# A change to a kernel

A Trainium2 kernel in raw Bass. Each change is traced through the code before it is run; then its result is given, and at the end why.

## The inputs

The reference program's inputs, by name, type and shape:

~~~text
x: float32 [8, 128, 128]
cond_1024: float32 [8, 128]
fside_Bx1x1024x16_0: float32 [8, 1, 128, 16]
L0_cond_router_W: float32 [256, 8]
L0_cond_router_bias: float32 [8]
L0_cond_w1: float32 [128, 256]
L0_cond_w3: float32 [128, 256]
L0_cond_w2: float32 [256, 128]
L0_cond_W1e: float32 [8, 128, 128]
L0_cond_W2e: float32 [8, 128, 128]
L0_ffn_router_w: float32 [8, 128]
L0_ffn_w1: float32 [128, 1536]
L0_ffn_w2: float32 [1536, 128]
L1_cond_W_z: float32 [128, 128]
L1_cond_U_z: float32 [128, 128]
L1_cond_C_z: float32 [128, 128]
L1_cond_b_z: float32 [128]
L1_cond_W_r: float32 [128, 128]
L1_cond_U_r: float32 [128, 128]
L1_cond_C_r: float32 [128, 128]
L1_cond_b_r: float32 [128]
L1_cond_W: float32 [128, 128]
L1_cond_U: float32 [128, 128]
L1_cond_C: float32 [128, 128]
L1_cond_b: float32 [128]
L1_ffn_W1: float32 [8, 128, 512]
L1_ffn_b1: float32 [8, 512]
L1_ffn_W2: float32 [8, 512, 128]
L1_ffn_b2: float32 [8, 128]
L1_ffn_gate_w: float32 [128, 8]
L1_ffn_gate_b: float32 [8]
L1_ffn_temperature: float32 []
L2_cond_W: float32 [128, 128]
L2_cond_fc_bias: float32 [128]
L2_ffn_gate_w: float32 [128, 8]
L2_ffn_gate_b: float32 [8]
L2_ffn_w1: float32 [8, 128, 512]
L2_ffn_b1: float32 [8, 512]
L2_ffn_w2: float32 [8, 512, 128]
L2_ffn_b2: float32 [8, 128]
L3_cond_Wx: float32 [128, 128]
L3_cond_Wh: float32 [128, 128]
L3_cond_b: float32 [128]
L3_ffn_P_w: float32 [64, 128]
L3_ffn_U1: float32 [12, 64]
L3_ffn_U2: float32 [12, 64]
L3_ffn_U3: float32 [12, 64]
L3_ffn_W1: float32 [12, 512, 128]
L3_ffn_W2: float32 [12, 128, 512]
L3_ffn_b2: float32 [12, 128]
~~~

## The kernel

This version passes the check below. Parts that the changes do not touch are left out, as marked.

~~~python
from contextlib import ExitStack
import concourse.bass as bass
from concourse import mybir
F32 = mybir.dt.float32
F32R = mybir.dt.float32r
ALU = mybir.AluOpType
ACT = mybir.ActivationFunctionType
AX = mybir.AxisListType
P = 128
B, T, D = 8, 128, 128
CT = 32
CHUNKS = T // CT
N = CT * B
TILES = N // P
E = 8
E3 = 12
NR3 = 3
F = 512
Q = F // P
R = 16
DA = 64
LU = E * Q // 2
RSQRT2 = 0.5 ** 0.5
L0_EARLY = "C0 C1 C2 C3 F0 F1 F2 F3 F4 F5 C4 C5".split()
L0_LATE = "C0 C1 C2 C3 F0 F1 C4 C5 F2 F3 F4 F5".split()
L0_UNITS = [("C", i, 0) for i in range(6)]
for k in range(1, CHUNKS):
    for u in L0_LATE if k == CHUNKS - 1 else L0_EARLY:
# ... lines 29 to 41 stand in the diff
    UNITS += layer_units("B", k, 0, LU - HOLD if k < CHUNKS - 1 else LU)
SLOTS = len(UNITS) + 2
AT = {u: n for n, u in enumerate(UNITS)}
# ... lines 45 to 51 stand in the diff
    return u[0] in "CF" and u[:2] != ("C", 0) or u[0] in "AB" and u[1] % 2 == 1
DOWNS = [n for n, u in enumerate(UNITS) if fills_y(u)]
# ... lines 54 to 62 stand in the diff
def x_early(n):
    stream, i, k = unit(n)
    return [("logits0", k)] if (stream, i) == ("A", 0) else [("logits1", k)] if (stream, i) == ("B", 0) else []
def x_mid(n):
    names = [(name, unit(n - lag)[2]) for name, lag, place in (
# ... lines 68 to 88 left out
def at(start, n):
    return slice(start, start + n)
def made_by_act(n):
    return sum(stream in "FAB" or stream == "C" and i > 1 for stream, i, c in UNITS[:n + 1])
class OwnOrder:
    def __init__(self, engine, sem):
        self.engine, self.sem, self.n = engine, sem, 0
# ... lines 96 to 99 left out
def adaln_ffn_program(nc, a, out):
    with ExitStack() as ctx:
        def sb(name, shape, dtype=F32, scope=ctx):
            return scope.enter_context(nc.sbuf_tensor(name, shape, dtype))
# ... lines 104 to 107 left out
        def sem(name):
            return ctx.enter_context(nc.semaphore(name))
        ident = sb("ident", [P, P])
# ... lines 111 to 128 left out
        inv_temp = sb("inv_temp", [P, 1])
# ... lines 130 to 136 left out
        xT = h3[:, B:]
# ... lines 138 to 143 left out
        c0 = (l2_in, sb("c0_odd", [P, N]))
        l1_x, l2_x = parts("l1_x", [P, N]), parts("l2_x", [P, N])
        gated = sb("gated", [P, 4, 512])
        acc_a = sb("acc_a", [P, TILES, D])
        acc_b = sb("acc_b", [P, TILES, D])
# ... lines 149 to 154 left out
        NG = TILES * NR3 * E3
        l3_cmp_a = sb("l3_cmp_a", [P, NG * E3])
        with ExitStack() as raw:
            stage = sb("stage", [P, E3 * F], scope=raw)
        l3_up_lo = sb("l3_up_lo", [P, E3, F], F32R)
        l3_up = (sb("l3_up_hi", [P, E3, F], F32R), l3_up_lo)
# ... lines 161 to 179 left out
        with ExitStack() as early:
            l0_up = sb("l0_up", [P, E, P], scope=early)
            l0_dn = sb("l0_dn", [P, E, D], scope=early)
            l0_w13 = sb("l0_w13", [P, 2, 2 * P], scope=early)
# ... lines 184 to 188 left out
            l0f_up = sb("l0f_up", [P, 12 * P], scope=early)
# ... lines 190 to 205 left out
        up, dn = ((l1_up_hi, l1_up_lo), (l2_up_hi, l2_up_lo)), (l1_dn, l2_dn)
# ... lines 207 to 214 left out
        gap = sb("gap", [P, NG])
        table = sb("table", [P, 1])
        comb = sb("comb", [P, NG])
        comb_x = sb("comb_x", [P, T * B // P * E])
        comb_a = sb("comb_a", [P, TILES * E])
        comb_b = sb("comb_b", [P, TILES * E])
        mix2 = sb("mix2", [P, TILES, E3])
        top = sb("top", [P, E])
        den = sb("den", [P, E])
        okay = sb("okay", [P, E])
        combT_a = sb("combT_a", [P, N])
        combT_b = sb("combT_b", [P, N])
        pair_w = sb("pair_w", [P, 4 * D], F32R)
        U = [psum("U0"), psum("U1")]
        Y = [psum("Y0"), psum("Y1")]
# ... lines 230 to 232 left out
        consts = sem("consts")
        ld_first, ld_l0f = sem("ld_first"), sem("ld_l0f")
        ld_x, ld_small, ld_l0, ld_gru = sem("ld_x"), sem("ld_small"), sem("ld_l0"), sem("ld_gru")
        ld_l1, ld_l2, ld_w1, ld_w2 = sem("ld_l1"), sem("ld_l2"), sem("ld_w1"), sem("ld_w2")
        u_full, u_free = sem("u_full"), sem("u_free")
        y_full, y_free = sem("y_full"), sem("y_free")
        m_full, m_free = sem("m_full"), sem("m_free")
# ... lines 240 to 251 stand in the diff
        scaled_hi, scaled_all = sem("scaled_hi"), sem("scaled_all")
        l3_hid_hi, l3_hid_all = sem("l3_hid_hi"), sem("l3_hid_all")
        relu_done = sem("relu_done")
        rnn_pre, rnn_h = sem("rnn_pre"), sem("rnn_h")
        l3_consts, l3_ready, out_done = sem("l3_consts"), sem("l3_ready"), sem("out_done")
        dve_own, pool_own = sem("dve_own"), sem("pool_own")
# ... lines 258 to 299 left out
        def _(sp):
# ... lines 301 to 327 left out
        def _(pool):
# ... lines 329 to 380 left out
        def _(sc):
# ... lines 382 to 389 left out
            def gru_gates_of(step):
                sc.wait_ge(gru_zr, 2 * step + 1)
                nc.scalar.activation(zr_s[:, 1, :], HH[:, at(step % CT * B, B)], ACT.Tanh, scale=0.5).then_inc(gru_gates, 1)
                sc.wait_ge(gru_zr, 2 * step + 2)
                nc.scalar.activation(zr_s[:, 0, :], ZR[:, at(step % CT * B, B)], ACT.Tanh, scale=0.5).then_inc(gru_gates, 1)
            def gru_cand_of(step):
                sc.wait_ge(gru_hh, step + 1)
                nc.scalar.activation(cand[:, :], HH[:, at(N + step % CT * B, B)], ACT.Tanh).then_inc(gru_cand, 1)
# ... lines 398 to 401 left out
            def hidden(n):
# ... lines 403 to 405 left out
                sc.wait_ge(u_full, U_X + n + 1)
                if (stream, i) == ("C", 0):
                    nc.scalar.activation(act[:, :], U[n % 2][:, :], ACT.Tanh, scale=0.5).then_inc(e_full, 1)
                elif stream == "C":
# ... lines 410 to 417 stand in the diff
                        last = nc.scalar.activation(gated[:, n % 4, h * N:(h + 1) * N], U[n % 2][:, h * N:(h + 1) * N],
                                                    ACT.Gelu, bias=b1T[:, col:col + 1])
                    last.then_inc(ga_full, 1)
            def square_l0(n):
                stream, i, k = unit(n)
                if stream == "F":
                    sc.wait_ge(relu_done, k * 6 + i + 1)
                    nc.scalar.activation(gated[:, n % 4, :], relu[:, i % 2, :], ACT.Square).then_inc(ga_full, 1)
            def sigmoid_l0(n):
                if unit(n - 5)[:2] == ("C", 5):
                    sc.wait_ge(m_free, m_of("logits", unit(n - 5)[2]) + 1)
                    nc.scalar.activation(sig_a[:, 0:TILES * E], score[:, 0:TILES * E], ACT.Sigmoid).then_inc(l0_sig, 1)
            def softmax_tanh(count, n):
                sc.wait_ge(soft_gap, count)
# ... lines 432 to 438 left out
            def l2_input(n):
                if unit(n - 4)[:2] == ("A", LU - 1):
                    k = unit(n - 4)[2]
                    sc.wait_ge(pre_full, k + 1)
                    nc.scalar.activation(l2_in[:, :], bank_of("zp", k)[:, 0:N], ACT.Gelu).then_inc(l2_gelu, 1)
            def up_high(n):
                for l in range(2):
                    if n not in UP_HI_SLOTS[l]:
                        continue
                    e = UP_HI_SLOTS[l].index(n)
                    if e == 0:
                        sc.wait_ge((ld_l1, ld_l2)[l], 16 * L12_LOADS)
                        if l == 1:
                            sc.wait_ge(y_full, DOWNS.index(AT["C", 5, CHUNKS - 1]) + 1)
                    nc.scalar.activation(up[l][0][:, e, :], (l1_up_raw, l2_up_raw)[l][:, e, :], ACT.Copy).then_inc(up_hi, 1)
            def l3_high(n):
                if n in W1_SLOTS:
                    e = W1_SLOTS.index(n)
                    sc.wait_ge(m_full, m_of("up", e) + 1)
                    nc.scalar.activation(l3_up[0][:, e, :], bank_of("up", e)[:, :], ACT.Copy).then_inc(w1_hi, 1)
                if 0 <= n - W2_SLOT < E3:
                    e = n - W2_SLOT
# ... lines 461 to 488 stand in the diff
                                     ACT.Copy).then_inc(scaled_hi, 1)
            def idle(*_):
                pass
            def l3(c, step, route_next):
                for half in range(2):
# ... lines 494 to 497 left out
                    sc.wait_ge(u_full, U0_L3 + c * 2 + half + 1)
                    sc.wait_ge(y_full, Y0_L3 + c * Y_L3)
                    nc.scalar.activation(gated[:, half, :], U[half][:, :], ACT.Gelu).then_inc(l3_hid, 1)
                    sc.wait_ge(l3_hid, 2 * c + half + 1)
                    nc.scalar.activation(hid3[0][:, half, :], gated[:, half, :], ACT.Copy).then_inc(l3_hid_hi, 1)
# ... lines 503 to 509 left out
        def _(dve):
            own = OwnOrder(dve, dve_own)
            v = nc.vector
            def tt(out, in0, in1, op):
                return v.tensor_tensor(out=out, in0=in0, in1=in1, op=op)
            def ts(out, in0, s1, op0, s2=None, op1=None):
                if op1 is None:
                    return v.tensor_scalar(out, in0, s1, None, op0)
                return v.tensor_scalar(out, in0, s1, s2, op0, op1)
            def stt(out, in0, scalar, in1, op0, op1):
                return v.scalar_tensor_tensor(out=out, in0=in0, scalar=scalar, in1=in1, op0=op0, op1=op1)
# ... lines 521 to 524 left out
            def by_tile(bank):
                return bank[:, 0:TILES * D].rearrange("p (i d) -> p i d", i=TILES)
# ... lines 527 to 560 left out
            def gru_reset(step):
                h = h_of(step - 1)
                dve.wait_ge(gru_gates, 2 * step + 1)
                if step:
                    dve.wait_ge(gru_h, step)
                stt(rh[:, :], zr_s[:, 1, :], 1.0, h, ALU.add, ALU.mult).then_inc(gru_rh, 1)
                dve.wait_ge(gru_gates, 2 * step + 2)
                own(stt(zh[:, :], zr_s[:, 0, :], 1.0, h, ALU.add, ALU.mult))
                own(stt(keep[:, :], zh[:, :], -0.5, h, ALU.mult, ALU.add))
            def gru_update(step):
                dve.wait_ge(gru_cand, step + 1)
                own(stt(fresh[:, :], zr_s[:, 0, :], 1.0, cand[:, :], ALU.add, ALU.mult))
                stt(h_of(step), fresh[:, :], 0.5, keep[:, :], ALU.mult, ALU.add).then_inc(gru_h, 1)
            def split_l1(step):
                if step % CT not in (CT // 2 + 4, CT - 1):
                    return
                half = step % CT == CT - 1
                if half:
                    dve.wait_ge(gru_h, step + 1)
                src = h_gru[:, at(step // CT % 2 * N + half * (N // 2), N // 2)]
                cols = at(half * (N // 2), N // 2)
                own(v.tensor_copy(l1_x[0][:, cols], src))
                tt(l1_x[1][:, cols], src, l1_x[0][:, cols], ALU.subtract).then_inc(l1_split, 1)
# ... lines 584 to 600 left out
            tt(grp(score, GX, E), grp(M[1], GX, E), okay[:, :].unsqueeze(1).to_broadcast([P, GX, E]), ALU.add).then_inc(m_free, 1)
            def route_c():
                dve.wait_ge(l0_sig, 1)
                own(tt(grp(gap, GX, E), grp(sig_a, GX, E), bc[:, 0:E].unsqueeze(1).to_broadcast([P, GX, E]), ALU.add))
                top_mask(gap, GX, E, 2, (relu[:, 0, :], relu[:, 1, :]))
                own(tt(comb_x[:, :], sig_a[:, 0:SX], mask[:, 0:SX], ALU.mult))
                own(v.tensor_reduce(out=den[:, 0:GX], in_=grp(comb_x, GX, E), axis=AX.X, op=ALU.add))
                own(ts(okay[:, 0:GX], den[:, 0:GX], 1e-9, ALU.is_gt))
                own(ts(den[:, 0:GX], den[:, 0:GX], 1e-9, ALU.add))
                own(v.reciprocal(den[:, 0:GX], den[:, 0:GX]))
                own(tt(den[:, 0:GX], den[:, 0:GX], okay[:, 0:GX], ALU.mult))
                own(tt(grp(comb_x, GX, E), grp(comb_x, GX, E), over(den, GX, E), ALU.mult))
# ... lines 613 to 634 stand in the diff
                rank_compare(sig_a, TILES, E, (cmp_a, cmp_b))
            def f_router_weights():
                own(tt(comb_b[:, :], sig_a[:, 0:S], mask[:, 0:S], ALU.mult))
                own(v.tensor_reduce(out=den[:, 0:TILES], in_=grp(comb_b, TILES, E), axis=AX.X, op=ALU.add))
                own(ts(den[:, 0:TILES], den[:, 0:TILES], 1e-20, ALU.add))
                own(v.reciprocal(den[:, 0:TILES], den[:, 0:TILES]))
                own(tt(grp(comb_b, TILES, E), grp(comb_b, TILES, E), over(den, TILES, E), ALU.mult))
            PAIR = [((i * 2 + e2) * D, e2, i) for e2 in range(2) for i in range(TILES)]
            def finish(n):
                stream, i, k = unit(n)
                if (stream, i) == ("C", 0):
                    dve.wait_ge(e_full, k + 1)
                    stt(silu[:, :], act[:, :], 1.0, U[n % 2][:, :], ALU.add, ALU.mult).then_inc(silu_done, 1)
                if (stream, i) == ("C", 1):
# ... lines 649 to 677 stand in the diff
            def later_set_up():
                m = taken("mid", 0)
                v.tensor_copy(l2_uT[:, :], m[:, 0:P])
                v.tensor_copy(l2_wT[:, :], m[:, P:2 * P]).then_inc(m_free, 1)
                m = taken("mid", 1)
                tt(pair_bias[:, 0:3 * D], pair_bias[:, 0:3 * D], m[0:40, 0:3 * D], ALU.add).then_inc(m_free, 1)
                own(tt(pair_bias[:, 3 * D:], pair_bias[:, 3 * D:], cond_pair[:, :], ALU.add))
                dve.wait_ge(m_free, m_of("mid", 1) + 1)
# ... lines 686 to 691 left out
                v.tensor_copy(l3_uT[:, :], m[0:DA, 256:256 + NR3 * E3]).then_inc(m_free, 1)
                dve.wait_ge(ld_gru, 16 * GRU_LOADS)
                ts(gru_u[:, 2, :], gru_u[:, 2, :], 0.5, ALU.mult).then_inc(set_up, 1)
            def take_sums(n):
                if n == MID_SLOT + 1:
# ... lines 697 to 717 stand in the diff
                        e = UP_HI_SLOTS[l].index(n - 1)
                        dve.wait_ge(up_hi, l * E + e + 1)
                        tt(up[l][1][:, e, :], (l1_up_raw, l2_up_raw)[l][:, e, :], up[l][0][:, e, :],
                           ALU.subtract).then_inc(up_split, 1)
            def route_f(n):
                for back in (6, 7, 8):
                    stream, i, k = unit(n - back)
                    if (stream, i) == ("C", 5):
                        if back == 6:
                            f_router_compare(k + 1)
                        elif back == 7:
                            rank_mask_top(TILES, E, 2, (cmp_a, cmp_b))
                        else:
                            f_router_weights()
            def add_layer(n):
                stream, i, k = unit(n)
                if stream and stream in "AB" and i % 2 == 1:
                    j, e = DOWNS.index(n), i // 2
# ... lines 736 to 742 stand in the diff
                   bc[:, (1 + l) * E:(2 + l) * E].unsqueeze(1).to_broadcast([P, TILES, E]), ALU.add).then_inc(m_free, 1)
                dve.wait_ge(m_free, m_of(f"logits{l}", k) + 1)
                if l == 0:
                    own(ts(score[:, 0:S], score[:, 0:S], inv_temp[:, 0:1], ALU.mult))
                softmax_gaps(TILES, E)
            def layer_sums(n):
                stream, i, k = unit(n - 3)
                if (stream, i) == ("A", LU - 1):
                    x = x1[:, at(k * N, N)]
                    tt(x, x, taken("sum0", k)[:, 0:N], ALU.add).then_inc(m_free, 1)
                    tt(z1m[:, :].rearrange("p (t b) -> p t b", b=B), taken("zp", k)[:, N:].rearrange("p (t b) -> p t b", b=B),
                       rank_mask[:, 0:B].unsqueeze(1).to_broadcast([P, CT, B]), ALU.mult).then_inc(z_scaled, 1)
                if (stream, i) == ("B", LU - 1):
                    tt(x3[:, at(k * N, N)], x1[:, at(k * N, N)], taken("sum1", k)[:, 0:N], ALU.add).then_inc(m_free, 1)
# ... lines 757 to 804 left out
            def taken_late(n):
# ... lines 806 to 811 left out
                if 0 <= n - W2_SLOT < E3:
                    e = n - W2_SLOT
                    dve.wait_ge(w2_hi, e + 1)
                    hi, lo = [half[:, e, :, :].rearrange("p q d -> p (q d)") for half in l3_dn]
                    tt(lo, bank_of("down", e)[:, :], hi, ALU.subtract).then_inc(m_free, 1)
            def l3_first(n):
# ... lines 818 to 822 left out
                if n == L3_SCORE + 3:
                    l3_mask()
# ... lines 825 to 857 stand in the diff
                dve.wait_ge(b_full, c * (E3 // 2) + j + 1)
                bank = (HH, U[1])[j % 2]
                done = c * (E3 // 2) + j
                dve.wait_ge(scaled_all, done - 1 - E3 // 4)
                tt(weighted[:, j % 2, :].rearrange("p (e n) -> p e n", e=2), bank[:, :].rearrange("p (e n) -> p e n", e=2),
                   l3_in.unsqueeze(1).to_broadcast([P, 2, N]), ALU.mult).then_inc(b_free, 1)
# ... lines 864 to 867 left out
            def l3_scale_first(j):
# ... lines 869 to 872 left out
                tt(l3_weighted[:, j % 2, :].rearrange("p (e n) -> p e n", e=2), bank[:, :].rearrange("p (e n) -> p e n", e=2),
                   l3_in.unsqueeze(1).to_broadcast([P, 2, N]), ALU.mult).then_inc(b_free, 1)
# ... lines 875 to 884 left out
            def l3(c, route_next):
# ... lines 886 to 904 left out
                for i in range(TILES):
                    for g in range(E3 // 4):
                        j = i * (E3 // 4) + g
                        dve.wait_ge(y_full, y0 + j + 1)
                        for e4 in range(4):
                            e = 4 * g + e4
                            ins = stt(acc_a[:, i, :], Y[j % 2][:, e4 * D:(e4 + 1) * D], mix2[:, i, e:e + 1], acc_a[:, i, :],
# ... lines 912 to 922 left out
        def _(pe):
            def mm(out, lhsT, rhs, start=True, stop=True, shared=False):
                return nc.tensor.matmul(out, lhsT, rhs, start=start, stop=stop, skip_group_check=shared)
            def mm3(out, lhsT, rhs, first, last):
                mm(out, lhsT[0], rhs[0], first, False)
                mm(out, lhsT[1], rhs[0], False, False)
                return mm(out, lhsT[0], rhs[1], False, last)
# ... lines 930 to 956 left out
            def later_set_up():
                pe.wait_ge(ld_small, 16 * SMALL)
                m = bank("mid", 0)
                nc.tensor.transpose(m[:, 0:P], l2_v[:, :], ident[:, :])
                nc.tensor.transpose(m[:, P:2 * P], l2_w_in[:, :], ident[:, :]).then_inc(m_full, 1)
                m = bank("mid", 1)
                pe.wait_ge(set_up, 2)
                mm(m[0:40, 0:3 * D], cond_tok[:, 0:40], gru_c[:, :]).then_inc(m_full, 1)
                m = bank("mid", 2)
                mm(m[:, 0:2 * E * Q], b1_in[:, :], ident[0:2 * E * Q, 0:2 * E * Q])
                mm(m[:, 128:128 + DA], l3_p_in[:, :], ident[0:DA, 0:DA])
                mm(m[0:DA, 256:256 + NR3 * E3], l3_u_in[:, :], ident[0:NR3 * E3, 0:NR3 * E3]).then_inc(m_full, 1)
# ... lines 969 to 972 left out
            def gru_gates_of(step):
                if step == 0:
                    pe.wait_ge(set_up, 3)
                else:
                    pe.wait_ge(gru_h, step)
                if step % CT == 0:
                    pe.wait_ge(m_free, m_of("f", step // CT) + 1)
                    gru_inputs(step // CT)
                h = h_gru[:, at((step - 1) % (2 * CT) * B, B)]
                for g in (1, 0):
                    mm((ZR, HH)[g][:, at(step % CT * B, B)], gru_u[:, g, :], h, False, False, True).then_inc(gru_zr, 1)
            def gru_cand_of(step):
                pe.wait_ge(gru_rh, step + 1)
                mm(HH[:, at(N + step % CT * B, B)], gru_u[:, 2, :], rh[:, :], False, False, True).then_inc(gru_hh, 1)
            def rnn_inputs(c):
                if c:
                    pe.wait_ge(rnn_h, c * CT)
                mm(ZR[:, 0:N], rnn_w[:, 0, :], x3[:, at(c * N, N)], True, False, True)
            def rnn_step(step):
                if step:
                    pe.wait_ge(rnn_h, step)
                mm(ZR[:, at(step % CT * B, B)], rnn_w[:, 1, :], h3[:, at(step * B, B)], False, False, True).then_inc(rnn_pre, 1)
            def wait_hidden(n):
                stream, i, k = unit(n)
                if (stream, i) == ("C", 0):
# ... lines 998 to 1011 stand in the diff
                    pe.wait_ge(ld_l0f, 16 * L0F_LOADS)
                if (stream, i) == ("F", 0):
                    pe.wait_ge(m_free, m_of("c", k) + 1)
                if (stream, i) == ("A", 0):
                    pe.wait_ge(l1_split, 2 * (k + 1))
                if (stream, i) == ("B", 0):
                    pe.wait_ge(m_free, m_of("zp", k) + 1)
                if stream in "AB" and k == 0 and i % 2 == 0:
# ... lines 1020 to 1045 stand in the diff
                j = DOWNS.index(last_half)
                if t == 0:
                    pe.wait_ge(ga_full, made_by_act(last_half))
                    pe.wait_ge(y_free, j - 1)
                    if (e, k) == (0, 0):
                        pe.wait_ge((ld_l1, ld_l2)[stream == "B"], 16 * L12_LOADS)
                for q in range(Q):
                    hid = gated[:, (last_half - 1 + q // 2) % 4, at((q % 2) * N + t * P, P)]
# ... lines 1054 to 1072 stand in the diff
                            last = mm(y[:, t * D:(t + 1) * D], hid, l0_w2[:, h, :], h == 0, h == 1)
                        elif stream == "C":
                            last = mm(y[:, (2 * t + h) * D:(2 * t + h + 1) * D], hid, l0_dn[:, 2 * (i - 2) + h, :])
                        elif i < 2:
# ... lines 1077 to 1083 stand in the diff
                    return
                if stream == "A":
                    pe.wait_ge(gru_h, (k + 1) * CT)
                    m, x = bank("logits0", k), h_gru[:, at(k % 2 * N, N)]
                else:
                    pe.wait_ge(m_free, m_of("zp", k) + 1)
                    m, x = bank("logits1", k), l2_in
                for t, xt in enumerate(tiles(x)):
                    last = mm(m[:, t * E:(t + 1) * E], xt, gate_w[:, int(stream == "B"), :])
                last.then_inc(m_full, 1)
# ... lines 1094 to 1100 stand in the diff
                    transpose_tiles(bank("f", k), acc_b)
                stream, i, k = unit(n - 5)
                if (stream, i) == ("C", 5):
                    pe.wait_ge(m_free, m_of("c", k) + 1)
# ... lines 1105 to 1108 left out
            def layer_sum(n):
# ... lines 1110 to 1114 left out
                pe.wait_ge(m_free, m_of(f"w{l}", k) + 1)
                mm(m[:, 0:N], b2[l][:, :], (combT_a, combT_b)[l][:, :], True, False, True)
                pe.wait_ge(y_free, DOWNS.index(n - 3) + 1)
# ... lines 1118 to 1125 left out
            def l2_inner(n):
                if unit(n - 3)[:2] == ("A", LU - 1):
# ... lines 1128 to 1130 left out
                    pe.wait_ge(m_free, m_of("sum0", k) + 1)
                    mm(m[:, 0:N], l2_wT[:, :], x, False, False, True)
                    mm(m[:, N:], l2_v[:, :], x, False, True, True).then_inc(m_full, 1)
            def comb_transposed(n):
                for l, stream in enumerate("AB"):
                    if unit(n - 6)[:2] == (stream, 0):
# ... lines 1137 to 1139 left out
                        for t in range(TILES):
                            last = mm(m[0:E, t * P:(t + 1) * P], (comb_a, comb_b)[l][:, t * E:(t + 1) * E], ident[:, :])
                        last.then_inc(m_full, 1)
# ... lines 1143 to 1148 stand in the diff
                                                   stage[:, e * F + q * P:e * F + (q + 1) * P], ident[:, :])
                    last.then_inc(m_full, 1)
            def transpose_w2(n):
# ... lines 1152 to 1188 left out
            def l3_first(n):
                if n == L3_ADDR:
                    l3_address(0, m_of("addr", 0), bank_of("addr", 0))
                if n == L3_SCORE:
# ... lines 1193 to 1205 stand in the diff
                        rnn_inputs(step // CT)
                    rnn_step(step)
                sums_l0(n)
                layer_sum(n)
# ... lines 1210 to 1227 stand in the diff
                if j == 1:
                    layer_sum(len(UNITS) + 2)
            def l3(c, step, route_next):
# ... lines 1231 to 1309 left out
~~~

## The check

Each version is built for the chip and then run in the instruction-level simulator with its race detector on. The run must end, and the outputs must be finite and agree with the reference within bounds. A version can fail by a data race, a semaphore race, a deadlock, NaN or inf, wrong values, a read of memory that it has not written, or a refusal by the build. The simulator fills memory that was never written with NaN and refuses most reads of bytes that still belong to an earlier tile.

## Change 1, to the kernel above

~~~diff
--- before.py
+++ after.py
@@ -29,13 +29,11 @@
         L0_UNITS += [(u[0], int(u[1]), k if u[0] == "C" else k - 1)]
 L0_UNITS += [("F", i, CHUNKS - 1) for i in range(6)]
 HOLD = 4
-TAKES = 8
 MID_SLOT = 7
-W1_EARLY = E3 - TAKES
 GRU_SLOT = L0_UNITS.index(("F", 5, 0)) + 5
 def layer_units(stream, k, first=0, last=LU):
     return [(stream, i, k) for i in range(first, last)]
-UNITS = L0_UNITS[:-HOLD] + [("W", W1_EARLY + i, 0) for i in range(TAKES)] + layer_units("A", 0) + L0_UNITS[-HOLD:]
+UNITS = L0_UNITS[:-HOLD] + layer_units("A", 0) + L0_UNITS[-HOLD:]
 UNITS += layer_units("B", 0, 0, LU - HOLD)
 for k in range(1, CHUNKS):
     UNITS += layer_units("A", k) + layer_units("B", k - 1, LU - HOLD)
@@ -45,7 +43,7 @@
 A_START = AT["A", 0, 0]
 C3 = AT["A", 0, CHUNKS - 1]
 UP_HI_SLOTS = [8 + e for e in range(E)], [A_START + 4 + 2 * e for e in range(E)]
-W1_SLOTS = [AT["A", 2 * e + 1, 1] for e in range(W1_EARLY)]
+W1_SLOTS = [AT["A", e + 1, CHUNKS - 1] for e in range(E3)]
 def unit(n):
     return UNITS[n] if 0 <= n < len(UNITS) else ("", 0, 0)
 def fills_y(u):
@@ -54,9 +52,12 @@
 def gru_steps(n):
     if n >= A_START:
         return [n - A_START + CT] if n - A_START < (CHUNKS - 1) * CT else []
-    if n < GRU_SLOT:
-        return []
-    return [n - GRU_SLOT]
+    return []
+def beat(n, quarter):
+    g = 4 * (n - GRU_SLOT) + quarter
+    if not GRU_SLOT <= n < A_START or g // 3 >= CT or g % 3 == 2:
+        return None, None
+    return (g // 3, None) if g % 3 == 0 else (None, g // 3)
 def rnn_steps(n):
     return [2 * (n - C3), 2 * (n - C3) + 1] if C3 <= n < C3 + CT else []
 L3_ADDR, L3_SCORE, L3_DW, W2_SLOT = [AT["B", i, CHUNKS - 1] for i in (1, 5, 12, 3)]
@@ -240,12 +241,12 @@
         e_full, ga_full, gd_full = sem("e_full"), sem("ga_full"), sem("gd_full")
         l3_hid = sem("l3_hid")
         set_up = sem("set_up")
-        acc_third, l0_sig, silu_done = sem("acc_third"), sem("l0_sig"), sem("silu_done")
+        l0_sig, silu_done = sem("l0_sig"), sem("silu_done")
         gru_zr, gru_gates, gru_rh = sem("gru_zr"), sem("gru_gates"), sem("gru_rh")
         gru_hh, gru_cand, gru_h = sem("gru_hh"), sem("gru_cand"), sem("gru_h")
         l1_split, z_scaled, pre_full, l2_gelu = sem("l1_split"), sem("z_scaled"), sem("pre_full"), sem("l2_gelu")
         up_hi, up_split = sem("up_hi"), sem("up_split")
-        w1_hi, w1_split, w2_hi = sem("w1_hi"), sem("w1_split"), sem("w2_hi")
+        w1_hi, w2_hi = sem("w1_hi"), sem("w2_hi")
         zeros, scaled_odd = sem("zeros"), sem("scaled_odd")
         soft_gap, soft_tanh, comb_ready = sem("soft_gap"), sem("soft_tanh"), sem("comb_ready")
         b_full, b_free = sem("b_full"), sem("b_free")
@@ -410,8 +411,6 @@
                     nc.scalar.activation(gated[:, n % 4, :], U[n % 2][:, :], ACT.Gelu).then_inc(ga_full, 1)
                 elif stream == "F":
                     nc.scalar.activation(relu[:, i % 2, :], U[n % 2][:, :], ACT.Relu).then_inc(relu_done, 1)
-                elif stream == "W":
-                    nc.scalar.activation(l3_up[0][:, i, :], U[n % 2][:, :], ACT.Copy).then_inc(w1_hi, 1)
                 else:
                     for h in range(2):
                         col = (stream == "B") * E * Q + 2 * i + h
@@ -461,28 +460,36 @@
                     sc.wait_ge(m_full, m_of("down", e) + 1)
                     nc.scalar.activation(l3_dn[0][:, e, :, :].rearrange("p q d -> p (q d)"), bank_of("down", e)[:, :],
                                          ACT.Copy).then_inc(w2_hi, 1)
-            for n in range(SLOTS):
+            for n in range(A_START):
+                for quarter in range(4):
+                    gates, cand_step = beat(n, quarter)
+                    if gates is not None:
+                        gru_gates_of(gates)
+                    if cand_step is not None:
+                        gru_cand_of(cand_step)
+                    if quarter == 1:
+                        sigmoid_l0(n)
+                    if quarter == 2:
+                        hidden(n)
+                    if quarter == 3:
+                        square_l0(n)
+                        up_high(n)
+            for n in range(A_START, SLOTS):
                 steps, rnn = gru_steps(n), rnn_steps(n)
-                for step in steps[:1]:
+                for step in steps:
                     gru_gates_of(step)
                     gru_cand_of(step)
                 for step in rnn[:1]:
                     rnn_step(step)
                 l2_input(n)
                 hidden(n)
+                l3_high(n - 1)
                 for step in rnn[1:]:
                     rnn_step(step)
                 sigmoid_l0(n)
                 routing(n)
-                for step in steps[1:]:
-                    gru_gates_of(step)
                 square_l0(n)
-                if n == A_START - 3:
-                    nc.scalar.activation(table[:, :], inv_temp[:, :], ACT.Gelu)
                 up_high(n)
-                l3_high(n - 1)
-                for step in steps[1:]:
-                    gru_cand_of(step)
             for j in range(E3 // 2):
                 sc.wait_ge(b_free, j + 1)
                 nc.scalar.activation(scaled[0][:, 2 * j:2 * j + 2, :].rearrange("p e n -> p (e n)"), l3_weighted[:, j % 2, :],
@@ -613,22 +620,20 @@
                 own(ts(okay[:, 0:GX], okay[:, 0:GX], -0.5, ALU.mult, 0.5, ALU.add))
                 own(tt(grp(mask, GX, E), grp(mask, GX, E), over(okay, GX, E), ALU.mult))
                 own(tt(comb_x[:, :], comb_x[:, :], mask[:, 0:SX], ALU.add))
-            def add_experts(count, bank, pieces, acc, comb, first=False, part=range(2 * TILES)):
-                dve.wait_ge(y_full, count)
-                for n, (col, i, e) in enumerate(pieces):
-                    if n not in part:
-                        continue
-                    src = Y[bank][:, col:col + D]
-                    weight = comb[:, i * E + e:i * E + e + 1]
-                    if first and n < TILES:
-                        ins = ts(acc[:, i, :], src, weight, ALU.mult)
-                    else:
-                        ins = stt(acc[:, i, :], src, weight, acc[:, i, :], ALU.mult, ALU.add)
-                    if n == len(pieces) - 1:
-                        ins.then_inc(y_free, 1)
-                        dve.wait_ge(y_free, count)
-                    elif n % TILES == TILES - 1:
-                        own(ins)
+            def add_expert(j, pieces, part, acc, comb, first=False):
+                if part == 0:
+                    dve.wait_ge(y_full, j + 1)
+                col, i, row, e = pieces[part]
+                src, weight = Y[j % 2][:, col:col + D], comb[:, row * E + e:row * E + e + 1]
+                if first and part < TILES:
+                    ins = ts(acc[:, i, :], src, weight, ALU.mult)
+                else:
+                    ins = stt(acc[:, i, :], src, weight, acc[:, i, :], ALU.mult, ALU.add)
+                if part == len(pieces) - 1:
+                    ins.then_inc(y_free, 1)
+                    dve.wait_ge(y_free, j + 1)
+                elif part % TILES == TILES - 1:
+                    own(ins)
             S = TILES * E
             def f_router_compare(k):
                 dve.wait_ge(l0_sig, k + 1)
@@ -649,29 +654,23 @@
                     dve.wait_ge(u_full, U_X + n + 1)
                     dve.wait_ge(silu_done, k + 1)
                     stt(gated[:, n % 4, :], silu[:, :], 0.5, U[n % 2][:, :], ALU.mult, ALU.mult).then_inc(gd_full, 1)
-            def add_l0(n, half):
+            def add_l0(n, part):
                 stream, i, k = unit(n)
                 if not stream or stream not in "CF" or n not in DOWNS:
                     return
-                j, part = DOWNS.index(n), range(half * TILES, (half + 1) * TILES)
+                j = DOWNS.index(n)
                 if (stream, i) == ("C", 1):
-                    if half == 0:
-                        return
-                    dve.wait_ge(y_full, j + 1)
-                    v.tensor_copy(comb_a[:, :], comb_x[:, k * S:(k + 1) * S])
-                    v.tensor_copy(acc_a[:, :, :], by_tile(Y[j % 2])).then_inc(y_free, 1)
-                    dve.wait_ge(y_free, j + 1)
+                    if part == 0:
+                        dve.wait_ge(y_full, j + 1)
+                        v.tensor_copy(acc_a[:, :, :], by_tile(Y[j % 2])).then_inc(y_free, 1)
+                        dve.wait_ge(y_free, j + 1)
                 elif stream == "C":
-                    add_experts(j + 1, j % 2, [(c, t, 2 * (i - 2) + e2) for c, e2, t in PAIR], acc_a, comb_a, part=part)
-                    if i == 5 and half == 1:
-                        ts(acc_a[:, :, :], acc_a[:, :, :], 1.0 / 3.0, ALU.mult).then_inc(acc_third, 1)
-                elif i == 0:
-                    if half == 1:
-                        add_experts(j + 1, j % 2, [(c, t, e2) for c, e2, t in PAIR], acc_b, comb_b, first=True)
-                elif i == 1:
-                    add_experts(j + 1, j % 2, [(c, t, 2 + e2) for c, e2, t in PAIR], acc_b, comb_b, part=part)
-                elif half == 0:
-                    add_experts(j + 1, j % 2, [(t * D, t, 2 + i) for t in range(TILES)], acc_b, comb_b)
+                    experts = [(c, t, k * TILES + t, 2 * (i - 2) + e2) for c, e2, t in PAIR]
+                    add_expert(j, experts, part, acc_a, comb_x)
+                elif i < 2:
+                    add_expert(j, [(c, t, t, 2 * i + e2) for c, e2, t in PAIR], part, acc_b, comb_b, i == 0)
+                elif part < TILES:
+                    add_expert(j, [(t * D, t, t, 2 + i) for t in range(TILES)], part, acc_b, comb_b)
             def taken(*name):
                 dve.wait_ge(m_full, m_of(*name) + 1)
                 return bank_of(*name)
@@ -697,21 +696,16 @@
                     later_set_up()
                 if n - 1 in W1_SLOTS:
                     e = W1_SLOTS.index(n - 1)
-                    dve.wait_ge(w1_hi, TAKES + e + 1)
+                    dve.wait_ge(w1_hi, e + 1)
                     tt(l3_up[1][:, e, :], bank_of("up", e)[:, :], l3_up[0][:, e, :], ALU.subtract).then_inc(m_free, 1)
                 stream, i, k = unit(n - 4)
                 if (stream, i) == ("C", 5):
-                    v.tensor_copy(c0[k % 2][:, :], taken("c", k)[:, 0:N]).then_inc(m_free, 1)
+                    ts(c0[k % 2][:, :], taken("c", k)[:, 0:N], 1.0 / 3.0, ALU.mult).then_inc(m_free, 1)
                 if (stream, i) == ("F", 5):
                     tt(x1[:, at(k * N, N)], xT[:, at(k * N, N)], taken("f", k)[:, 0:N], ALU.add).then_inc(m_free, 1)
                 stream, i, k = unit(n - 5)
                 if (stream, i) == ("C", 5):
                     v.tensor_copy(score[:, 0:S], taken("logits", k)[:, 0:S]).then_inc(m_free, 1)
-            def take_w1(n):
-                stream, e, _ = unit(n)
-                if stream == "W":
-                    dve.wait_ge(w1_hi, e - W1_EARLY + 1)
-                    tt(l3_up[1][:, e, :], U[n % 2][:, :], l3_up[0][:, e, :], ALU.subtract).then_inc(w1_split, 1)
             def up_low(n):
                 for l in range(2):
                     if n - 1 in UP_HI_SLOTS[l]:
@@ -736,7 +730,8 @@
                     acc, comb_l = ((acc_a, comb_a), (acc_b, comb_b))[stream == "B"]
                     if e == 0:
                         dve.wait_ge(comb_ready, 2 * k + (stream == "B") + 1)
-                    add_experts(j + 1, j % 2, [(t * D, t, e) for t in range(TILES)], acc, comb_l, e == 0)
+                    for part in range(TILES):
+                        add_expert(j, [(t * D, t, t, e) for t in range(TILES)], part, acc, comb_l, e == 0)
             def routing_scores(l, k):
                 bank = taken(f"logits{l}", k)
                 tt(grp(score, TILES, E), grp(bank, TILES, E),
@@ -825,33 +820,47 @@
                 if n == L3_SCORE + 4:
                     softmax_terms(2 * CHUNKS + 1, GR, E3)
                     softmax_combine(GR, E3, comb)
-            for n in range(SLOTS):
+            for n in range(A_START):
+                for quarter in range(4):
+                    gates, cand_step = beat(n, quarter)
+                    if gates is not None:
+                        gru_reset(gates)
+                    if cand_step is not None:
+                        gru_update(cand_step)
+                        split_l1(cand_step)
+                    if quarter == 0:
+                        finish(n - 1)
+                        if n == 2:
+                            route_c()
+                    if quarter == 1:
+                        route_f(n)
+                    if quarter == 2:
+                        take_sums(n)
+                    add_l0(n - 3, quarter)
+                    if quarter == 3:
+                        up_low(n)
+            for n in range(A_START, SLOTS):
                 steps = gru_steps(n)
                 taken_late(n - 1)
-                if steps:
-                    gru_reset(steps[0])
+                for step in steps:
+                    gru_reset(step)
                 finish(n - 1)
-                if n == 2:
-                    route_c()
                 add_l0(n - 3, 0)
+                add_l0(n - 3, 1)
                 if unit(n - 3)[1] == LU - 1:
                     add_layer(n - 3)
-                if steps:
-                    gru_update(steps[0])
+                for step in steps:
+                    gru_update(step)
                 route_f(n)
-                take_w1(n)
                 take_sums(n)
-                for step in steps[1:]:
-                    gru_reset(step)
-                add_l0(n - 3, 1)
+                add_l0(n - 3, 2)
+                add_l0(n - 3, 3)
                 layer_sums(n)
                 routing(n)
                 l3_first(n)
                 if unit(n - 3)[1] != LU - 1:
                     add_layer(n - 3)
                 up_low(n)
-                for step in steps[1:]:
-                    gru_update(step)
                 for step in steps:
                     split_l1(step)
             def l3_scale(c, j):
@@ -998,14 +1007,29 @@
                     pe.wait_ge(silu_done, k + 1)
                 elif (stream, i) == ("C", 1):
                     pe.wait_ge(gd_full, k + 1)
-                elif stream == "W":
-                    pe.wait_ge(w1_split, i - W1_EARLY + 1)
                 else:
                     pe.wait_ge(ga_full, made_by_act(n))
-            def project(n):
+            def project(n, halves=(0, 1)):
                 stream, i, k = unit(n)
                 if not stream:
                     return
+                if 0 in halves:
+                    project_waits(n)
+                for h in halves:
+                    u = U[n % 2][:, h * N:(h + 1) * N]
+                    if stream in "AB":
+                        cols = at((2 * i + h) % Q * P, P)
+                        last = mm3(u, [w[:, i // 2, cols] for w in up[stream == "B"]],
+                                   [x[:, :] for x in (l1_x, l2_x)[stream == "B"]], True, True)
+                    elif stream == "F":
+                        last = mm(u, l0f_up[:, at((2 * i + h) * P, P)], c0[k % 2][:, :])
+                    else:
+                        w = l0_w13[:, i, h * P:(h + 1) * P] if i < 2 else l0_up[:, 2 * (i - 2) + h, :]
+                        last = mm(u, w, xT[:, k * N:(k + 1) * N])
+                if 1 in halves:
+                    last.then_inc(u_full, 1)
+            def project_waits(n):
+                stream, i, k = unit(n)
                 if n == 0:
                     pe.wait_ge(ld_l0, 16 * L0_LOADS)
                 if (stream, i, k) == ("F", 0, 0):
@@ -1020,26 +1044,6 @@
                     pe.wait_ge(up_split, (stream == "B") * E + i // 2 + 1)
                 if n >= 2:
                     wait_hidden(n - 2)
-                if stream == "W":
-                    if i == W1_EARLY:
-                        pe.wait_ge(ld_w1, 16)
-                    for q in range(Q):
-                        last = nc.tensor.transpose(U[n % 2][:, q * P:(q + 1) * P],
-                                                   stage[:, i * F + q * P:i * F + (q + 1) * P], ident[:, :])
-                    last.then_inc(u_full, 1)
-                    return
-                for h in range(2):
-                    u = U[n % 2][:, h * N:(h + 1) * N]
-                    if stream in "AB":
-                        cols = at((2 * i + h) % Q * P, P)
-                        last = mm3(u, [w[:, i // 2, cols] for w in up[stream == "B"]],
-                                   [x[:, :] for x in (l1_x, l2_x)[stream == "B"]], True, True)
-                    elif stream == "F":
-                        last = mm(u, l0f_up[:, at((2 * i + h) * P, P)], c0[k % 2][:, :])
-                    else:
-                        w = l0_w13[:, i, h * P:(h + 1) * P] if i < 2 else l0_up[:, 2 * (i - 2) + h, :]
-                        last = mm(u, w, xT[:, k * N:(k + 1) * N])
-                last.then_inc(u_full, 1)
             def down_layer(n):
                 stream, i, k = unit(n)
                 e, t, last_half = i // 2, i % 2, n + (i % 2 == 0)
@@ -1054,19 +1058,20 @@
                     last = mm(Y[j % 2][:, t * D:(t + 1) * D], hid, dn[stream == "B"][:, e, q, :], q == 0, q == Q - 1)
                 if t == 1:
                     last.then_inc(y_full, 1)
-            def down(n):
+            def down(n, halves=(0, 1)):
                 stream, i, k = unit(n)
-                if not stream or stream == "W" or (stream, i) == ("C", 0):
+                if not stream or (stream, i) == ("C", 0):
                     return
                 if stream in "AB":
                     down_layer(n)
                     return
                 j = DOWNS.index(n)
-                wait_hidden(n)
-                if j >= 2:
-                    pe.wait_ge(y_free, j - 1)
+                if 0 in halves:
+                    wait_hidden(n)
+                    if j >= 2:
+                        pe.wait_ge(y_free, j - 1)
                 y = Y[j % 2]
-                for t in range(TILES):
+                for t in halves:
                     for h in range(2):
                         hid = gated[:, n % 4, h * N + t * P:h * N + (t + 1) * P]
                         if stream == "C" and i == 1:
@@ -1077,7 +1082,8 @@
                             last = mm(y[:, (2 * t + h) * D:(2 * t + h + 1) * D], hid, l0f_dn[:, 2 * i + h, :])
                         else:
                             last = mm(y[:, t * D:(t + 1) * D], hid, l0f_dn[:, 2 * i + h, :], h == 0, h == 1)
-                last.then_inc(y_full, 1)
+                if 1 in halves:
+                    last.then_inc(y_full, 1)
             def logits(n):
                 stream, i, k = unit(n)
                 if not stream or stream not in "AB" or i:
@@ -1094,7 +1100,7 @@
             def sums_l0(n):
                 stream, i, k = unit(n - 4)
                 if (stream, i) == ("C", 5):
-                    pe.wait_ge(acc_third, k + 1)
+                    pe.wait_ge(y_free, DOWNS.index(n - 4) + 1)
                     transpose_tiles(bank("c", k), acc_a)
                 if (stream, i) == ("F", 5):
                     pe.wait_ge(y_free, DOWNS.index(n - 4) + 1)
@@ -1143,6 +1149,8 @@
             def transpose_w1(n):
                 if n in W1_SLOTS:
                     e = W1_SLOTS.index(n)
+                    if e == 0:
+                        pe.wait_ge(ld_w1, 16)
                     m = bank("up", e)
                     for q in range(Q):
                         last = nc.tensor.transpose(m[:, q * P:(q + 1) * P],
@@ -1193,13 +1201,28 @@
                     l3_scores(m_of("addr", 0), m_of("score", 0), bank_of("score", 0))
                 if n == L3_DW:
                     l3_weights(0, m_of("dw", 0), bank_of("dw", 0))
-            for n in range(SLOTS):
-                steps, rnn = gru_steps(n), rnn_steps(n)
-                for step in steps[:1]:
+            for n in range(A_START):
+                for quarter in range(4):
+                    gates, cand_step = beat(n, quarter)
+                    if gates is not None:
+                        gru_gates_of(gates)
+                    if cand_step is not None:
+                        gru_cand_of(cand_step)
+                    if quarter < 2:
+                        project(n, (quarter,))
+                    else:
+                        if quarter == 2:
+                            sums_l0(n)
+                        down(n - 2, (quarter - 2,))
+                if n == MID_SLOT:
+                    later_set_up()
+            for n in range(A_START, SLOTS):
+                rnn = rnn_steps(n)
+                for step in gru_steps(n):
                     gru_gates_of(step)
                 logits(n)
                 project(n)
-                for step in steps[:1]:
+                for step in gru_steps(n):
                     gru_cand_of(step)
                 for step in rnn[:1]:
                     if step % CT == 0:
@@ -1210,18 +1233,12 @@
                 l2_pre(n)
                 comb_transposed(n)
                 down(n - 2)
-                for step in steps[1:]:
-                    gru_gates_of(step)
                 for step in rnn[1:]:
                     rnn_step(step)
-                if n == MID_SLOT:
-                    later_set_up()
                 transpose_w1(n)
                 l2_inner(n)
                 l3_first(n)
                 transpose_w2(n)
-                for step in steps[1:]:
-                    gru_cand_of(step)
             pe.wait_ge(l3_consts, 1)
             for j in range(E3 // 2):
                 l3_broadcast(0, j)
~~~

### Trace

1. The diff in order.
- Units: `TAKES` and the eight W units go. `W1_SLOTS` becomes twelve slots of A, chunk 3.
- GRU schedule: `gru_steps` is empty before `A_START`, and `beat(n, quarter)` replaces it there.
- Semaphores: `acc_third` and `w1_split` go.
- ACT: the W branch and the Gelu table warm-up go. There is a quartered loop before `A_START`, and `l3_high(n - 1)` moves up after it.
- DVE: `add_experts` becomes `add_expert`, one piece per call. `comb_x` is read in place of the copy in `comb_a`. The factor 1/3 moves from `acc_a` to `c0`. `take_w1` goes, and the loop is quartered.
- PE: `project` and `down` are split in halves, the W transposes into U go, `sums_l0` waits on `y_free`, `transpose_w1` waits on `ld_w1`, and the loop is quartered.

2. Slot numbers. CHUNKS is 4. Chunk 0 has C0..C5 at slots 0..5. Chunk 1 (early order) has C0..C3 at 6..9, F0..F5 of chunk 0 at 10..15, and C4, C5 at 16, 17. Chunk 2 is 18..29 and chunk 3 is 30..41. Six F units follow and the last four are held, so `A_START` = 44 (formerly 52). `GRU_SLOT` = 15 + 5 = 20.

3. Does `beat` issue all 32 steps? Slots 20..43 give 24 * 4 = 96 quarters, so g is 0..95 and g // 3 is 0..31. Each step has gates at g % 3 == 0 and its candidate at g % 3 == 1. The last candidate is g = 94, slot 43, quarter 2. Step 32 then starts at slot 44. The count closes.

4. Do the removed units disturb parity? Eight is a multiple of both 2 and 4, so `U[n % 2]` and `gated[:, n % 4]` keep their phase. W never filled Y, and `made_by_act` never counted it.

5. Does splitting `project` and `down` break accumulation? For C and F each U half is one starting matmul. In Y the t=0 pair is complete before t=1 starts. A later start clears has_written bits of the bank, not data, as the Trainium skill's PSUM page states, so the finished half keeps its values. GRU matmuls between halves go to ZR and HH. Harmless.

6. The 1/3. `acc_a` is now transposed unscaled after `pe.wait_ge(y_free, DOWNS.index(n - 4) + 1)`, an increment attached to the last `stt`, and `ts(c0..., 1.0 / 3.0, ...)` scales it. For C5 at s, the next C1 copy into `acc_a` is issued by DVE at s+5, after `taken("c", k)` at s+4, so the PE read is finished. `comb_x` index (k*2+t)*8+e equals the old copy from column k*S. It has 64 columns, ending exactly at k=3, t=1, e=7.

7. W1. `stage` and `l3_up_lo` are both 12 * 512 * 4 = 24576 B, and the allocation order puts one over the other. Expert e of lo is written after `w1_hi`, which follows `m_full` of the transpose reading stage e. The new `ld_w1` wait stands before e=0. Around slot C3+6, "w0" and "up" 5 share a slot. The code freeing w0 lies in left-out lines, so no fault is claimed there.

8. F0 of each chunk: are its weights ready? `add_l0(n - 3, quarter)` at n=13 takes unit(10) = ("F", 0, 0). The branch is `elif i < 2: add_expert(j, [...], part, acc_b, comb_b, i == 0)`, with no exemption for part 0. In quarter 0 of slot 13 DVE thus issues `ts(acc[:, i, :], src, weight, ALU.mult)` with weight = comb_b column 0.
 The writer is `f_router_weights()`, called by `route_f(n)` at back == 8: unit(13 - 8) = unit(5) = ("C", 5, 0). That is also slot 13, but under `if quarter == 1`, after the quarter 0 call. The removed code had F0 only under `if half == 1`, which followed `route_f(n)`.

9. Has anything printed written `comb_b` by then? `route_c` writes `comb_x`. The layer routing uses `comb_b` only for B, after slot 44. The F router writes it first in slot 13, quarter 1. So the part 0 read finds memory that was never written, which is NaN in the simulator. `acc_b[:, 0, :]` becomes NaN, part 2 adds onto it, and it flows through bank "f" to `x1` and to the outputs. Later chunks (F0 at 22 and 34, added at 25 and 37, with C5 at 17 and 29) would use the previous chunk's weights for that piece.

10. Can slot 13 be reached? `finish(12)` needs nothing from a GRU beat, because n < 20. At slot 10 ACT's `sigmoid_l0(10)` waits for `take_sums(10)` of DVE, which has no beat in front of it. Slot 13 is reached on every schedule.

11. The same sigmoid with beats. At n=22, unit(17) = ("C", 5, 1). ACT in quarter 1 waits `m_free` for ("logits", 1). DVE makes that increment in `take_sums(22)` in quarter 2, but g = 4*2+2 = 10 puts candidate 3 first in that quarter. `gru_update(3)` waits `gru_cand` 4, which ACT issues in quarter 2, after its blocked sigmoid. DVE waits for ACT and ACT waits for DVE: a second certain fault, a deadlock at slot 22.

12. ACT's `l3_high(n - 1)` after `hidden(n)`: u_full of slot n already implies that PE finished slot n-1, so no new block arises. A first-layer wait on `y_free` for part 3 is equally plain.

13. Weighing. Two faults hold on every schedule. The unwritten `comb_b` read is executed by DVE in slot 13, nine slots before the cycle between ACT and DVE in slot 22. The forecast is that NaN turns up first, in `acc_b` on the way. The deadlock would be the report if the run is judged only by its ending or if the cycle is found at build time.

Verdict before the run: it produces NaN or inf (chance of passing: 2 in 100).

### Result

The version read memory that it had not written, or went out of bounds.

~~~text
RuntimeError: Attempt to read data for sbuf tensor comb_b (id: 112) accessed memory that's uninitialized
~~~

## Trying a fix

Steps 8 and 9 found this: uninitialized `comb_b` is the weight of F0's part 0 in slot 13. The repair must place F0's parts after `route_f` and, since slot 45 transposes `acc_b` for F5, after `take_sums`. Moving only `route_f` would leave that overwrite.

~~~diff
--- before.py
+++ after.py
@@ -468,5 +468,5 @@
                     if cand_step is not None:
                         gru_cand_of(cand_step)
-                    if quarter == 1:
+                    if quarter == 3:
                         sigmoid_l0(n)
                     if quarter == 2:
@@ -668,6 +668,11 @@
                     experts = [(c, t, k * TILES + t, 2 * (i - 2) + e2) for c, e2, t in PAIR]
                     add_expert(j, experts, part, acc_a, comb_x)
-                elif i < 2:
-                    add_expert(j, [(c, t, t, 2 * i + e2) for c, e2, t in PAIR], part, acc_b, comb_b, i == 0)
+                elif i == 0:
+                    if part >= TILES:
+                        for piece in at((part - TILES) * TILES, TILES).indices(2 * TILES)[:1]:
+                            for late in range(piece, piece + TILES):
+                                add_expert(j, [(c, t, t, e2) for c, e2, t in PAIR], late, acc_b, comb_b, True)
+                elif i == 1:
+                    add_expert(j, [(c, t, t, 2 + e2) for c, e2, t in PAIR], part, acc_b, comb_b)
                 elif part < TILES:
                     add_expert(j, [(t * D, t, t, 2 + i) for t in range(TILES)], part, acc_b, comb_b)
@@ -722,5 +727,4 @@
                         elif back == 7:
                             rank_mask_top(TILES, E, 2, (cmp_a, cmp_b))
-                        else:
                             f_router_weights()
             def add_layer(n):
~~~

F0's four pieces now run in parts 2 and 3, after the weights and `take_sums`. Weights move to slot 44, after F5's last use of `comb_b` and before layer routing, which likely shares scratch. The ACT sigmoid moves to quarter 3, behind the candidate beat, which breaks step 11's hidden cycle at slot 22. Left-out scratch and bank orders around slots 44 and C3+6 remain the risk; passing is more likely than not. Chance of passing: 66 in 100.

The patched version passed the check.

The run confirms the three edits together. None was tested alone, nor was the patched version run on a chip. F0's late parts cure the unwritten read and the `acc_b` overwrite; F0 gives up its spread over four quarters. The shared scratch that moved the weights is a guess at left-out lines. "Weights move to slot 44" holds for C5 of chunk 3; the earlier chunks' weights move to slots 12, 24 and 36.

## Why change 1 failed

DVE issues its calls in the order of its quarters, so each read of a chunk's weights has to stand behind the call that writes them. Before the change all of F0 waited for `half == 1`, behind `route_f(n)` and `take_sums(n)`.

A second rule covers ACT and DVE: where DVE's beat waits for ACT's, ACT may not wait, ahead of its own beat, for something that DVE makes behind that beat. Before the change slot 22 kept it: its GRU step stood ahead of the sigmoid on ACT and ahead of `take_sums` on DVE.

Both rules come from the code's issue order. A chip would be harmed: part 0 uses leftover bytes in chunk 0. It would then stop in the cycle of step 11 at slot 22; cycles of the same form stand at slots 34 (candidate 19) and 42 (gates 30). Without these cycles part 0 would use the previous chunk's weights in chunks 1 and 2 (slots 25 and 37).

The trace in hindsight. The forecast named the right read but the wrong form of failure. Steps 8 and 9 decided it.

Step 13 is false where it says "NaN turns up first": the checker refused the read itself, before any NaN result. Step 9 errs in the same way where it has `acc_b[:, 0, :]` become NaN and flow to the outputs.

Step 9 leaves out chunk 3: F0 at slot 42 is added in slot 45, where parts 0 and 1 precede `route_f(n)` for C5 at 37. They also precede `taken("f", 2)` in that slot, with nothing printed ordering PE's transpose of `acc_b` first. The patched version holds F0 back to parts 2 and 3, which removes both; that failure was not run.

Step 11's deadlock recounts correctly (g = 10, candidate 3) but was not run. The patched version lacks it, since `sigmoid_l0(n)` stands in quarter 3. Step 7's doubt about "w0" rested on left-out lines, and the pass shows no fault there.

To carry over. When a slot's work is cut into quarters, place each piece's read of a shared weight buffer against the quarter of the call that writes it, starting with the first chunk. Where the checker tracks written bytes, expect the read itself to be refused, not a later NaN.
